# Message summation: the per-tile waits before the TensorE matmuls move to the sync engine, with a precomputed slot table

A Trainium2 kernel in raw Bass, reviewed for correctness before it was run.

## The reference

~~~python
import numpy as np
import jax
import jax.numpy as jnp
def _softmax(x, axis=-1):
    return jax.nn.softmax(x, axis=axis)
def _gelu(x):
    return jax.nn.gelu(x, approximate=True)
def _silu(x):
    return jax.nn.silu(x)
def _sigmoid(x):
    return jax.nn.sigmoid(x)
def _layernorm(x, axis=-1, eps=1e-05):
    m = jnp.mean(x, axis=axis, keepdims=True)
    v = jnp.var(x, axis=axis, keepdims=True)
    return (x - m) / jnp.sqrt(v + eps)
def _scatter_add(tgt, idx, src, axis=0):
    return tgt.at[idx].add(src)
def _segment_sum(src, seg, n):
    return jax.ops.segment_sum(src, seg, n)
kernel_name = 'mk_gnn_ffn_d1_gnn_r8_1947c7'
def setup_inputs(seed: int=0):
    np.random.seed(seed)
    _w = jnp.asarray
    def _rec_inputs():
        import jax
        import jax.numpy as jnp
        _gk = jax.random.key(seed)
        x = -6.415e-05 + 1 * jax.random.normal(jax.random.fold_in(_gk, 1), (2500, 512), jnp.float32)
        src = jax.random.randint(jax.random.fold_in(_gk, 2), (40000,), 0, 2500, jnp.int32)
        dst = jax.random.randint(jax.random.fold_in(_gk, 3), (40000,), 0, 2500, jnp.int32)
        _o = jnp.argsort(dst, stable=True)
        src = src[_o]
        dst = dst[_o]
        return (x, src, dst)
    x, src, dst = _rec_inputs()
    def _L0_gnn_setup():
        import jax, jax.numpy as jnp
        import numpy as np
        N = 2500
        E = 40000
        F_IN = 512
        HEADS = 8
        D = 64
        ALPHA = 0.2
        EPS = 1e-16
        def _gat_forward(x, edge_index, W_e, W_r, a):
            src = edge_index[0]
            dst = edge_index[1]
            h_e = jnp.einsum('nf,hfd->hnd', x, W_e)
            h_r = jnp.einsum('nf,hfd->hnd', x, W_r)
            a_src, a_dst, a_dif, a_abs, a_prd = jnp.split(a, 5, axis=1)
            s_src = jnp.einsum('hnd,hd->hn', h_e, a_src)[:, src]
            s_dst = jnp.einsum('hnd,hd->hn', h_e, a_dst)[:, dst]
            hr_src = h_r[:, src]
            hr_dst = h_r[:, dst]
            diff = hr_dst - hr_src
            score = s_src + s_dst + jnp.einsum('hed,hd->he', diff, a_dif) + jnp.einsum('hed,hd->he', jnp.abs(diff), a_abs) + jnp.einsum('hed,hd->he', hr_src * hr_dst, a_prd)
            alpha = jax.nn.leaky_relu(score, negative_slope=ALPHA)
            alpha_t = alpha.T
            m = jax.ops.segment_max(alpha_t, src, num_segments=N)
            ex = jnp.exp(alpha_t - m[src])
            denom = jax.ops.segment_sum(ex, src, num_segments=N)[src]
            att = ex / (denom + EPS)
            msg = att[:, :, None] * jnp.transpose(h_e[:, dst], (1, 0, 2))
            out = jax.ops.segment_sum(msg, src, num_segments=N)
            return out.reshape(N, HEADS * D)
        key = jax.random.key(seed)
        k1, k2, k3, k4, k5 = jax.random.split(key, 5)
        x = jax.random.normal(k1, (N, F_IN), dtype=jnp.float32)
        edge_index = jax.random.randint(k2, (2, E), 0, N, dtype=jnp.int64)
        s_w = np.sqrt(2.0 / (F_IN + D))
        W_e = jax.random.normal(k3, (HEADS, F_IN, D), dtype=jnp.float32) * s_w
        W_r = jax.random.normal(k4, (HEADS, F_IN, D), dtype=jnp.float32) * s_w
        s_a = np.sqrt(2.0 / (1 + 5 * D))
        a = jax.random.normal(k5, (HEADS, 5 * D), dtype=jnp.float32) * s_a
        return {'x': x, 'edge_index': edge_index, 'W_e': W_e, 'W_r': W_r, 'a': a}
    _L0_gnn_all = _L0_gnn_setup()
    _L0_gnn_in = {k: v for k, v in _L0_gnn_all.items() if k in ('W_e', 'W_r', 'a')}
    del _L0_gnn_all
    def _L0_ffn_setup():
        import jax, jax.numpy as jnp
        import numpy as np
        B, L, D, H, E, K = (8, 1024, 512, 256, 8, 2)
        SCALE = 0.02
        key = jax.random.key(seed)
        ks = jax.random.split(key, 6)
        return {'x': jax.random.normal(ks[0], (B, L, D), dtype=jnp.float32), 'Wg': jax.random.normal(ks[1], (D, E), dtype=jnp.float32) * SCALE, 'W1': jax.random.normal(ks[2], (E, D, H), dtype=jnp.float32) * SCALE, 'b1': jax.random.normal(ks[3], (E, H), dtype=jnp.float32) * SCALE, 'W2': jax.random.normal(ks[4], (E, H, D), dtype=jnp.float32) * SCALE, 'b2': jax.random.normal(ks[5], (E, D), dtype=jnp.float32) * SCALE}
    _L0_ffn_all = _L0_ffn_setup()
    _L0_ffn_in = {k: v for k, v in _L0_ffn_all.items() if k in ('Wg', 'W1', 'b1', 'W2', 'b2')}
    del _L0_ffn_all
    return {'x': x, 'src': src, 'dst': dst, 'L0_gnn_W_e': _L0_gnn_in['W_e'], 'L0_gnn_W_r': _L0_gnn_in['W_r'], 'L0_gnn_a': _L0_gnn_in['a'], 'L0_ffn_Wg': _L0_ffn_in['Wg'], 'L0_ffn_W1': _L0_ffn_in['W1'], 'L0_ffn_b1': _L0_ffn_in['b1'], 'L0_ffn_W2': _L0_ffn_in['W2'], 'L0_ffn_b2': _L0_ffn_in['b2']}
def reference(x, src, dst, L0_gnn_W_e, L0_gnn_W_r, L0_gnn_a, L0_ffn_Wg, L0_ffn_W1, L0_ffn_b1, L0_ffn_W2, L0_ffn_b2):
    import jax
    import jax.numpy as jnp
    def _L0_gnn_ref(x, edge_index, W_e, W_r, a):
        import jax, jax.numpy as jnp
        import numpy as np
        N = 2500
        E = 40000
        F_IN = 512
        HEADS = 8
        D = 64
        ALPHA = 0.2
        EPS = 1e-16
        def _gat_forward(x, edge_index, W_e, W_r, a):
            src = edge_index[0]
            dst = edge_index[1]
            h_e = jnp.einsum('nf,hfd->hnd', x, W_e)
            h_r = jnp.einsum('nf,hfd->hnd', x, W_r)
            a_src, a_dst, a_dif, a_abs, a_prd = jnp.split(a, 5, axis=1)
            s_src = jnp.einsum('hnd,hd->hn', h_e, a_src)[:, src]
            s_dst = jnp.einsum('hnd,hd->hn', h_e, a_dst)[:, dst]
            hr_src = h_r[:, src]
            hr_dst = h_r[:, dst]
            diff = hr_dst - hr_src
            score = s_src + s_dst + jnp.einsum('hed,hd->he', diff, a_dif) + jnp.einsum('hed,hd->he', jnp.abs(diff), a_abs) + jnp.einsum('hed,hd->he', hr_src * hr_dst, a_prd)
            alpha = jax.nn.leaky_relu(score, negative_slope=ALPHA)
            alpha_t = alpha.T
            m = jax.ops.segment_max(alpha_t, src, num_segments=N)
            ex = jnp.exp(alpha_t - m[src])
            denom = jax.ops.segment_sum(ex, src, num_segments=N)[src]
            att = ex / (denom + EPS)
            msg = att[:, :, None] * jnp.transpose(h_e[:, dst], (1, 0, 2))
            out = jax.ops.segment_sum(msg, src, num_segments=N)
            return out.reshape(N, HEADS * D)
        return _gat_forward(x, edge_index, W_e, W_r, a)
    def _L0_ffn_ref(x, Wg, W1, b1, W2, b2):
        import jax, jax.numpy as jnp
        import numpy as np
        B, L, D, H, E, K = (8, 1024, 512, 256, 8, 2)
        SCALE = 0.02
        b, l, d = x.shape
        xt = x.reshape(-1, d)
        T = xt.shape[0]
        gate = jax.nn.softmax(xt @ Wg, axis=-1)
        topv, topi = jax.lax.top_k(gate, K)
        topv = topv / (jnp.sum(topv, axis=-1, keepdims=True) + 1e-06)
        scores = jnp.zeros((T, E), dtype=xt.dtype).at[jnp.arange(T)[:, None], topi].set(topv)
        out = jnp.zeros_like(xt)
        for e in range(E):
            h = jax.nn.gelu(xt @ W1[e] + b1[e], approximate=False)
            ye = h @ W2[e] + b2[e]
            out = out + ye * scores[:, e:e + 1]
        return out.reshape(b, l, d)
    edge_index = jnp.stack([src, dst])
    x = x + _L0_gnn_ref(_layernorm(x, axis=-1), edge_index, L0_gnn_W_e, L0_gnn_W_r, L0_gnn_a)
    x = x + _L0_ffn_ref(_layernorm(x, axis=-1)[None], L0_ffn_Wg, L0_ffn_W1, L0_ffn_b1, L0_ffn_W2, L0_ffn_b2)[0]
    return x
_drawn_inputs = setup_inputs
def setup_inputs(seed=0):
    import zlib
    import numpy as np
    out = dict(_drawn_inputs(seed))
    spreads = {}
    factors = {'L0_ffn_b1': 25.5, 'L0_ffn_b2': 4.487}
    for name, (base, spread) in spreads.items():
        noise = np.random.default_rng([zlib.crc32(name.encode()), seed]).standard_normal(out[name].shape)
        drawn = base * np.exp(spread * noise) if base else spread * noise
        out[name] = jnp.asarray(drawn.astype(out[name].dtype))
    for name, factor in factors.items():
        out[name] = (out[name] * factor).astype(out[name].dtype)
    return out
~~~

## The kernel before

This version passed the check below.

Parts that the change does not touch are left out, as marked.

~~~python
from contextlib import ExitStack
import concourse.bass as bass
from concourse import mybir
F32 = mybir.dt.float32
BF16 = mybir.dt.bfloat16
I32 = mybir.dt.int32
U32 = mybir.dt.uint32
ALU = mybir.AluOpType
ACT = mybir.ActivationFunctionType
AX_X = mybir.AxisListType.X
P = 128
N = 2500
F = 512
NB = -(-N // P)
TAIL = N - (NB - 1) * P
HEADS = 8
D = F // HEADS
CH = F // P
E = 40000
EROWS = 80
EC = E // EROWS
Q = 336
GT = 4
G = Q // GT
STRIPS = 14
TG = G // STRIPS
SQ = Q // STRIPS
L = SQ * P
LC = GT * P
TW = F + HEADS
RADIX = 4096
PAD = RADIX - 1
TOP = (NB * P - 1) * RADIX + PAD
SLOPE = 0.2
EPS = 1e-5
BIG = 1.0e30
EXPERTS = 8
HID = 256
HCH = HID // P
NT = (2 * N + EXPERTS * (P - 1)) // P
STAT_ENDS = (8, 15, NB)
STAT_PARTS = (slice(0, 4), slice(4, 12), slice(12, NB))
RING, FLAT, LRING, SOON = 5, 3, 4, 1
ORDER = [(tg, st) for tg in range(TG) for st in range(STRIPS)]
KEY_TURNS = ((16, "r", 0), (16, "e", 2), (18, "r", 0), (18, "e", 3))
assert EROWS * EC == E and Q * P >= E + (NB - 1) * (P - 1) and STRIPS * TG == G and EROWS <= 96 and EC <= F
AHEAD = 6
HOME = GT * TW + F
WIDE_AT = (GT - 1) * TW
ROWS_ROOM = 2 * CH * LC * 2 + (RING - FLAT) * HOME
SLOTS = 2
HW = D + 1
# ... lines 53 to 59 left out
class Space:
    def __init__(self, nc, ctx):
        self.nc, self.ctx = nc, ctx
    def sb(self, name, shape, dt=F32):
        return self.ctx.enter_context(self.nc.sbuf_tensor(name, shape, dt))
    def ps(self, name, shape, dt=F32):
        return self.ctx.enter_context(self.nc.psum_tensor(name, shape, dt))
# ... lines 67 to 84 left out
def project_and_sort(nc, k, sem, x, src, dst, we, wr, a, table_d, both_d, he_d, local_d):
    x_sb, hrs = k["x_sb"], k["hrs"]
    XB, SB, XT, AR = 6, 6, 4, 4
    with ExitStack() as ctx:
# ... lines 89 to 192 left out
        def on_gpsimd(pool):
# ... lines 194 to 204 left out
            link(pool.iota(number_i, pattern=[[1, F]], base=0, channel_multiplier=0))
            pool.tensor_copy(number[:, :], number_i).then_inc(number_made, 1)
            pool.wait_ge(number_made, 1)
            pool.tensor_copy(k["iota"][:, :], number_i[:, 0:P]).then_inc(number_made, 1)
            pool.wait_ge(ident_made, 1)
            link(pool.tensor_scalar(minus_bf[:, :], k["ident"][:, :], -1.0, None, ALU.mult))
            pool.nop().then_inc(ident_made, 1)
            link(pool.tensor_copy(k["ident_bf"][:, :], k["ident"][:, :]))
            link(pool.memset(shift[:, :], 0.0))
# ... lines 214 to 222 left out
            for t in range(TG + 1):
                link(pool.affine_select(out=k["pick"][:, t, :, 0:STRIPS, :], in_=k["pick"][:, t, :, 0:STRIPS, :],
                                        compare_op=ALU.not_equal, fill=1.0, base=-t,
                                        pattern=[[0, CH], [-TG, STRIPS], [0, 2]], channel_multiplier=1))
            pool.nop().then_inc(ident_made, 1)
            for b in range(0, NB, 2):
                pool.wait_ge(row_ready, b // 2 + 1)
# ... lines 230 to 238 left out
            for n in range(SOON):
                tg, st = ORDER[n]
                q = (st * TG + tg) * GT
                for t in range(GT):
                    wide = t == GT - 1
                    pool.indirect_dma_start(k["gd"][:, n, t * TW:HOME if wide else (t + 1) * TW], None, both_d if wide else table_d,
                                            bass.IndirectOffsetOnAxis(ap=k["target"][:, q + t:q + t + 1], axis=0)).then_inc(k["rows_in"][n], 16)
        def on_scalar(act):
            act.dma_start(a_all[:, :, 0:3 * D], a[:, 0:3 * D].partition_broadcast(P)).then_inc(ain, 16)
# ... lines 248 to 324 left out
        def on_tensor(pe):
            def turn(b):
                pe.wait_ge(xn_ready, b + 1)
                if b >= 2:
# ... lines 329 to 332 left out
            def project_r(b):
# ... lines 334 to 336 left out
                for c in range(CH):
# ... lines 338 to 340 left out
                    if c == CH - 1:
                        done.then_inc(hr_done, 1)
                    key_point(b, "r", c)
            def project_e(b):
# ... lines 345 to 348 left out
                for c in range(CH):
                    done = pe.matmul(e_ps[:, b % 2, :], xt[:, b % XT, c, :], w_e[:, c, :], start=(c == 0), stop=(c == CH - 1))
                    if c == CH - 1:
                        done.then_inc(he_done, 1)
                    key_point(b, "e", c)
            def project_lin(b):
# ... lines 355 to 402 left out
        def on_vector(dve):
# ... lines 404 to 478 left out
            def come_back(n):
                dve.nop().then_inc(key_out, 1)
                dve.wait_ge(key_turned, n + 1)
                link(dve.tensor_copy(key[at[0]][:, :], k_ps[:, :]))
# ... lines 483 to 546 left out
            for m in (6, 7):
# ... lines 548 to 553 left out
                if m == 6:
                    finish(7)
            dve.nop().then_inc(key_out, 1)
            finish(8)
            finish(9)
# ... lines 559 to 564 left out
            link(dve.scalar_tensor_tensor(k["target"][:, :], pad_b, float(-PAD), part_b, ALU.mult, ALU.add))
            dve.nop().then_inc(extracted, 1)
            link(dve.tensor_copy(whole, turn_in[:, :]))
            link(dve.tensor_scalar(part, whole, PAD, None, ALU.bitwise_and))
# ... lines 569 to 571 left out
            link(dve.scalar_tensor_tensor(k["local_rows"][:, :], is_pad, float(P), part, ALU.mult, ALU.add))
            dve.nop().then_inc(extracted, 1)
            link(dve.tensor_scalar(part, whole, 12, None, ALU.logical_shift_right))
            link(dve.scalar_tensor_tensor(segment[:, :], part, 2.0, is_pad, ALU.mult, ALU.add))
            dve.nop().then_inc(key_out, 1)
            mark(dve.tensor_tensor(k["runs"][:, 1:F], segment[:, 1:F], segment[:, 0:F - 1], ALU.is_equal))
            split_lins()
# ... lines 579 to 584 left out
            dve.wait_ge(k["dve_chain"].sem, k["dve_chain"].count)
            dve.nop().then_inc(extracted, 1)
        return dict(sync=on_sync, gpsimd=on_gpsimd, scalar=on_scalar, tensor=on_tensor, vector=on_vector)
def score_edges(nc, k, sem, a, table_d, both_d, local_d, he_d, early_d):
    PICK_AT, LEAD_AT = 2, 2 + TG + 1
    hrs, lins, att = k["hrs"], k["lins"], k["att"]
    raw, heads, cin = k["raw_a"], k["heads"], k["cin"]
    with ExitStack() as ctx:
# ... lines 593 to 631 left out
        def on_sync(sp):
# ... lines 633 to 637 left out
            for n in range(LRING, G):
                tg, st = order[n]
                sp.wait_ge(hots, n - LRING + 1)
                sp.dma_start(spread[:, n % LRING, :], local_d[st * TG + tg, :].partition_broadcast(P)).then_inc(locs[n % LRING], 16)
                keep_early(n - LRING)
# ... lines 643 to 652 left out
        def on_gpsimd(pool):
            for n in range(SOON, G):
# ... lines 655 to 661 left out
                for t in range(GT):
                    wide = t == GT - 1
                    pool.indirect_dma_start(home_of(n)[:, t * TW:HOME if wide else (t + 1) * TW], None, both_d if wide else table_d,
                                            bass.IndirectOffsetOnAxis(ap=k["target"][:, q + t:q + t + 1], axis=0)).then_inc(got[r], 16)
            for j in range(FLAT, RING):
                pool.wait_ge(early_out[j], 16 * len(range(j, G, RING)))
# ... lines 668 to 670 left out
            for n in range(AHEAD):
                q = message_tile(n)
                for t in range(GT - 1):
                    pool.indirect_dma_start(k["msg_rows"][:, n, t * F:(t + 1) * F], None, he_d,
                                            bass.IndirectOffsetOnAxis(ap=k["target"][:, q + t:q + t + 1], axis=0)).then_inc(k["msg_rows_in"][n], 16)
        def on_vector(dve):
            link = k["dve_chain"].on(dve)
            mark = k["dve_chain"].mark
            def one_hot(n):
                dve.wait_ge(locs[n % LRING], 16 * (n // LRING + 1))
                dve.tensor_scalar(hot[:, n % 2, :], spread[:, n % LRING, :], k["line"][:, :], None, ALU.is_equal).then_inc(hots, 1)
            def subtract(n, t):
                if t == 0:
# ... lines 684 to 731 left out
            for n in range(G + 2):
# ... lines 733 to 744 left out
                if n < G:
                    subtract(n, 2)
                if inside(n - 1):
                    times(n - 1, 1)
                if n < G:
                    subtract(n, 3)
                    add_lin(n)
                if inside(n - 1):
                    times(n - 1, 2)
                if 0 <= n - LEAD_AT < TG:
                    lead_penalties(n - LEAD_AT)
                for step in range(4):
                    if n >= STRIPS + 4 + step and (n - 4 - step) % STRIPS == 0 and n - 4 - step < G:
                        strip_scores((n - 4 - step) // STRIPS - 1, step)
            dve.memset(k["none"][:, :], 0.0)
            dve.tensor_scalar(k["turn_i"][:, :], k["tile_block_i"][0:1, :], -1.0, float(NB), ALU.mult, ALU.add)
            link(dve.tensor_scalar(k["not_before"][:, :], k["tile_block_i"][:, :], k["line"][:, :], float(NB - 1), ALU.add, ALU.is_ge))
            dve.nop().then_inc(k["ends_counted"], 1)
            dve.tensor_reduce(k["through"][:, :], k["not_before"][:, :], AX_X, ALU.add).then_inc(k["ends_counted"], 1)
            for step in range(4):
                strip_scores(TG - 1, step)
            dve.wait_ge(k["dve_chain"].sem, k["dve_chain"].count)
            mark(dve.tensor_copy(ends[:, 1:2], fw[:, L - 1:L]))
            link(dve.tensor_reduce(ends[:, 3:4], fpart[:, :], AX_X, ALU.max))
            dve.nop().then_inc(ask, 1)
            dve.wait_ge(rows_up, 1)
            link(dve.tensor_copy(hm[:, :, :, :, :].rearrange("p n c h s -> p (n c) h s"),
                                 lin_row[0:1, :].rearrange("p (x s h) -> p x h s", s=16, h=2)))
            flat = lambda t, n: t[:, n, :, :, :].rearrange("p c h s -> p (c h s)")
            mark(dve.tensor_tensor_scan(flat(run, 0), flat(hm, 0), flat(hm, 1), -BIG, ALU.add, ALU.max))
            link(dve.tensor_tensor_scan(flat(run, 1)[:, ::-1], flat(hm, 2)[:, ::-1], flat(hm, 3)[:, ::-1], -BIG,
                                        ALU.add, ALU.max))
            mark(dve.tensor_copy(cin[:, 0, :, 1:16, :].rearrange("p c s h -> p c h s"), run[:, 0, :, :, 0:15]))
            link(dve.tensor_copy(cin[:, 1, :, 0:15, :].rearrange("p c s h -> p c h s"), run[:, 1, :, :, 1:16]))
            dve.nop().then_inc(ask, 1)
            dve.wait_ge(cols_down, 1)
            mark(dve.tensor_tensor(carry[:, 0:1], pen[:, 0:1], gs_ps[:, 0, 0:1], ALU.add))
# ... lines 782 to 789 left out
        def on_tensor(pe):
            pe.wait_ge(k["extracted"], 3)
            def pick(t):
                n = t + PICK_AT
                i = use(n, 0) - 1
                pe.wait_ge(dready, i - 2)
                width = LC if t < TG else 1
                pe.matmul(gs_ps[:, i % 3, 0:width], k["pick"][:, t, :, :, :].rearrange("p c s h -> p (c s h)"),
                          k["runs"][:, 0:width], start=True, stop=True).then_inc(picked, 1)
            def blocks_of(n):
# ... lines 800 to 805 left out
            def fetch(n, t, blk):
                pe.wait_ge(hots, n + 1)
                if use(n, t) >= 3:
                    pe.wait_ge(dready, use(n, t) - 2)
# ... lines 810 to 815 left out
                pe.matmul(lin_ps[:, n % 2, t * 3 * HEADS:(t + 1) * 3 * HEADS], h,
                          lins[:, bass.ds(blk, 1), :, :].rearrange("p a i f -> p (a i f)"),
                          start=True, stop=True).then_inc(gathered, 1)
            def turn(n, c):
                pe.wait_ge(dready, use(n, GT - 1) + 1)
                if CH * n + c >= 2:
# ... lines 822 to 904 left out
def sum_messages(nc, k, sem, x, he_d, early_d, wg, xn_d):
    RING, ROWS = 4, AHEAD
    GB = 4
    LAST = STAT_ENDS[-2]
    COPIED_BY_DVE = (NB - 3, NB - 1)
    by_dve = lambda b: sum(c <= b for c in COPIED_BY_DVE)
    x_sb, acc, att = k["x_sb"], k["acc"], k["att"]
    accs = acc.rearrange("p (b h w) -> p b h w", h=HEADS, w=HW)
    st = k["st"]
    with ExitStack() as ctx:
        s = Space(nc, ctx)
        g = k["msg_rows"].rearrange("p r (t c h d) -> p r t c h d", t=GT, c=CH, h=2)
        msg = s.sb("msg", [P, RING, GT * HEADS * HW])
        msgs = msg[:, :, :].rearrange("p r (t c h w) -> p r t c h w", t=GT, c=CH, h=2)
        halves = msg[:, :, :].rearrange("p r (t j w) -> p r t j w", t=GT, j=2)
        hot = s.sb("hot", [P, RING, GT, P])
        small = k["rows"][:, ROWS * GT * F:]
        rden = small[:, 0:NB * HEADS].rearrange("p (b h) -> p b h", h=HEADS)
        mv = s.sb("mv2", [P, NB, 2])
# ... lines 924 to 926 left out
        rstd = s.sb("rstd2", [P, NB])
        through_i = s.sb("tiles_through_i", [1, P], I32)
        wg_sb = small[:, NB * HEADS:NB * HEADS + CH * 32].rearrange("p (c e) -> p c e", c=CH)
        sum_parts = small[:, NB * HEADS + CH * 32:NB * HEADS + CH * 32 + 32]
        lt = hot[:, 0:2, :, :].rearrange("p r t n -> p r (t n)")
        xn = k["rows"][:, 0:NB * F].rearrange("p (b f) -> p b f", f=F)
        xt = msg[:, 0:2, 0:CH * GB * P].rearrange("p r (c n) -> p r c n", c=CH)
        m_ps = s.ps("m_ps", [P, SLOTS, 2, F])
        t_ps = s.ps("t_ps2", [P, 2, F])
        g_ps = s.ps("g_ps", [P, NB, EXPERTS])
        l_ps = m_ps[:, 0, :, :]
        half_of = lambda ap: ap.rearrange("p (j h) w -> p j (h w)", j=2)
        hots, summed = sem("m_weights_then_hots"), sem("m_tiles_summed_and_one")
        made = sem("m_made")
        got = k["msg_rows_in"]
        xback, clear = sem("x_back"), sem("x_tail_clear")
        freed, evacuated, ends_turned, ends_ready = sem("slot_free"), sem("block_out"), sem("ends_turned"), sem("ends_ready")
        turn_i, through, none, ends_counted = k["turn_i"], k["through"], k["none"], k["ends_counted"]
        att_turned, att_kept = k["att_turned"], k["att_kept"]
        rden_ready, scaled, xadd, stats = sem("rden_ready"), sem("acc_scaled"), sem("x_added"), sem("stats2")
        rready, rdone, normed, wgin, gate_made = sem("var_ready2"), sem("root_done2"), sem("norm_ready2"), sem("wg_in"), sem("gate_constants")
        xn_ready, xn_late, tp, xt_ready, gated = sem("xn_ready2"), sem("xn_late"), sem("x_turned2"), sem("xt_ready2"), sem("gated")
        scaled_act, xt_late = sem("acc_scaled_by_act"), sem("xt_ready_by_dve")
        SCALED_BY_ACT = (2, 4, 7, 9, 12, 14)
        logit, kept = sem("logit_parts_done"), sem("logit_parts_kept")
        first_tile = message_tile
        loaded = k["msg_row_loaded"]
        rows_landed = lambda n: 16 * (GT - 1) * (n // ROWS + 1)
        row_loaded = lambda n: 16 * (n // ROWS + 1)
        slot_of = lambda o: (o + 1) % SLOTS
        block_at = lambda i: NB - 1 - i
        FIRST = NB - SLOTS
        def wait_normal(eng, b):
            if b < LAST:
                eng.wait_ge(xn_ready, b + 1)
            else:
                eng.wait_ge(xn_late, b - LAST + 1)
        def on_sync(sp):
            for n in range(AHEAD, G):
                r, lo = n % ROWS, first_tile(n) // GT * P
                sp.wait_ge(made, GT * (n - ROWS + 1))
                sp.dma_start(g[:, r, GT - 1, :, :, :].rearrange("p c h d -> p (c h d)"), early_d[lo:lo + P, :]).then_inc(loaded[r], 16)
                b = n - 2 * AHEAD
                if 0 <= b < NB:
                    if b == NB - 1:
                        sp.wait_ge(clear, 1)
                    rows = P if b < NB - 1 else TAIL
                    sp.dma_start(x_sb[0:rows, b, :], x[b * P:b * P + rows, :]).then_inc(xback, 16)
                if b == NB:
                    sp.wait_ge(gate_made, 1)
                    sp.dma_start(wg_sb[:, :, 0:EXPERTS], wg.rearrange("(c p) e -> p c e", p=P)).then_inc(wgin, 16)
            for b in range(0, NB, 2):
                wait_normal(sp, b + 1)
                if b + 1 >= LAST > b:
                    wait_normal(sp, b)
                lo = block_at(b + 1)
# ... lines 983 to 985 left out
        def on_gpsimd(pool):
# ... lines 987 to 989 left out
            for c in range(CH):
                pool.affine_select(out=sum_parts[:, :], in_=sum_parts[:, :], compare_op=ALU.not_equal, fill=1.0,
                                   base=-32 * c, pattern=[[-1, 32]], channel_multiplier=1).then_inc(gate_made, 1)
                pool.wait_ge(gate_made, c + 3)
            for n in range(AHEAD, G):
                r, q = n % ROWS, first_tile(n)
                pool.wait_ge(made, GT * (n - ROWS + 1))
                for t in range(GT - 1):
                    pool.indirect_dma_start(g[:, r, t, :, :, :].rearrange("p c h d -> p (c h d)"), None, he_d,
                                            bass.IndirectOffsetOnAxis(ap=k["target"][:, q + t:q + t + 1], axis=0)).then_inc(got[r], 16)
            pool.wait_ge(rden_ready, 1)
            for b in range(NB):
                if b in SCALED_BY_ACT:
                    continue
                if b >= FIRST:
                    pool.wait_ge(rden_ready, 2)
                row = accs[:, b, :, 0:D]
                pool.tensor_tensor(row, row, bcast(rden[:, b, :], 2, D), ALU.mult).then_inc(scaled, 1)
        def on_scalar(act):
            act.wait_ge(ends_ready, 1)
            for o in range(NB):
                end = act.value_load(through_i[0:1, o:o + 1], min_val=1, max_val=Q + 1)
                act.wait_ge(summed, end)
                sums = m_ps[:, slot_of(o), :, 0:HEADS // 2 * HW]
                act.copy(half_of(accs[:, o, :, :]), sums).then_inc(evacuated, 1)
                if o + SLOTS < NB:
                    act.wait_ge(evacuated, o + 1)
                    act.copy(sums, none[:, :].unsqueeze(2).to_broadcast([P, 2, HEADS // 2 * HW])).then_inc(freed, 1)
            def take_root(n):
                act.wait_ge(rready, n + 1)
                cols = slice(0 if n == 0 else STAT_ENDS[n - 1], STAT_ENDS[n])
                act.activation(root[:, cols], var[:, cols], ACT.Sqrt).then_inc(rdone, 1)
            def normalise(b):
                act.wait_ge(normed, 1 + sum(b >= end for end in STAT_ENDS))
                act.activation(xn[:, block_at(b), :], x_sb[:, block_at(b), :], ACT.Identity, bias=move[:, b:b + 1],
# ... lines 1025 to 1055 left out
        def on_vector(dve):
# ... lines 1057 to 1059 left out
            dve.wait_ge(att_kept, TG - 1)
            for o in range(SLOTS):
                dve.memset(m_ps[:, slot_of(o), :, 0:HEADS // 2 * HW], 0.0).then_inc(freed, 1)
            def weigh(n, t):
                r, tg, strip = n % RING, (G - 1 - n) % TG, (G - 1 - n) // TG
                weight = att[:, tg * GT + t, :, strip, :]
                if 0 < GT * n + GT - 1 - t < GT * (AHEAD + 2):
                    dve.wait_ge(made, GT * n + GT - 1 - t)
                dve.tensor_tensor(msgs[:, r, t, :, :, 0:D], g[:, n % ROWS, t, :, :, :], bcast(weight, 3, D),
                                  ALU.mult).then_inc(made, 1)
            for n in range(G):
                r, tg, strip = n % RING, (G - 1 - n) % TG, (G - 1 - n) // TG
                if n >= RING:
                    dve.wait_ge(summed, GT * (n - RING + 1) + 1)
                q = first_tile(n)
                if n < TG:
                    dve.wait_ge(att_kept, n + 1)
                dve.tensor_tensor(hot[:, r, :, :], bcast(k["iota"][:, :], 1, GT), bcast(k["local"][:, q:q + GT], 2, P),
                                  ALU.is_equal).then_inc(hots, 1)
                dve.tensor_copy(msgs[:, r, :, :, :, D], att[:, tg * GT:(tg + 1) * GT, :, strip, :]).then_inc(hots, 1)
                dve.wait_ge(got[n % ROWS], rows_landed(n))
                dve.wait_ge(loaded[n % ROWS], row_loaded(n))
                for t in range(GT - 1, -1, -1):
                    weigh(n, t)
                if n == 1:
                    dve.memset(x_sb[:, NB - 1, :], 0.0).then_inc(clear, 1)
                if n == 0:
                    dve.wait_ge(ends_turned, 1)
                    dve.tensor_scalar(through_i[:, :], g_ps[0:1, 0:P // EXPERTS, :].rearrange("p b e -> p (b e)"), 1.0, None,
                                      ALU.add).then_inc(ends_ready, 1)
            for n, part in enumerate((slice(0, FIRST), slice(FIRST, NB))):
                dve.wait_ge(evacuated, part.stop)
                flat = rden[:, part, :].rearrange("p b h -> p (b h)")
                link(dve.tensor_scalar(rden[:, part, :], accs[:, part, :, D], 1e-16, None, ALU.add))
                dve.reciprocal(flat, flat).then_inc(rden_ready, 1)
            dve.wait_ge(xback, 16 * NB)
            def settle(n):
                cols = slice(0 if n == 0 else STAT_ENDS[n - 1], STAT_ENDS[n])
                dve.wait_ge(rdone, n + 1)
                settle_roots(dve, link, mv[:, cols, 0], var[:, cols], root[:, cols], rstd[:, cols],
                             move[:, cols]).then_inc(normed, 1)
            begun = 0
            for b in range(NB + 1):
                if b < NB:
                    if b in SCALED_BY_ACT:
# ... lines 1105 to 1121 left out
                    begun = b
            settle(len(STAT_ENDS) - 1)
            dve.wait_ge(normed, len(STAT_ENDS))
            for b in range(LAST, NB):
                dve.tensor_scalar(xn[:, block_at(b), :], x_sb[:, block_at(b), :], mv[:, b, 0:1], rstd[:, b:b + 1],
                                  ALU.subtract, ALU.mult).then_inc(xn_late, 1)
            for b in COPIED_BY_DVE:
                dve.wait_ge(tp, b + 1)
                dve.wait_ge(logit, b // GB - 1)
                dve.tensor_copy(xt[:, b // GB % 2, :, b % GB * P:(b % GB + 1) * P],
                                t_ps[:, b % 2, :].rearrange("p (c n) -> p c n", c=CH)).then_inc(xt_late, 1)
            dve.wait_ge(gated, NB // GB)
            dve.tensor_copy(k["logits"][:, :, :], g_ps[:, :, :])
        def on_tensor(pe):
            pe.wait_ge(ends_counted, 2)
            pe.transpose(g_ps[0:1, 0:P // EXPERTS, :].rearrange("p b e -> p (b e)"), through[:, :], k["ident"][:, :]).then_inc(ends_turned, 1)
            pe.nop().then_inc(summed, 1)
            for n in range(G):
                r, q = n % RING, first_tile(n)
                _, turn = nc.values_load_multi_w_load_instructions(
                    turn_i[0:1, q:q + GT], engines=[mybir.EngineType.PE], min_val=1, max_val=NB)
                for t in range(GT - 1, -1, -1):
                    i = GT * n + GT - 1 - t
                    pe.wait_ge(freed, turn[t])
                    pe.wait_ge(hots, 2 * (n + 1))
                    pe.wait_ge(made, i + 1)
                    for j in range(2):
                        last = pe.matmul(m_ps[:, bass.ds(turn[t] & (SLOTS - 1), 1), j, 0:HEADS // 2 * HW].rearrange("p a f -> p (a f)"),
                                         hot[:, r, t, :], halves[:, r, t, j, :], start=False, stop=True, skip_group_check=True)
                    last.then_inc(summed, 1)
            def wait_turned(b):
                pe.wait_ge(xt_ready, b + 1 - by_dve(b))
                if by_dve(b):
                    pe.wait_ge(xt_late, by_dve(b))
            def logits(group):
                wait_turned((group + 1) * GB - 1)
                if group >= 2:
                    pe.wait_ge(kept, group - 1)
                for c in range(CH):
                    last = pe.matmul(l_ps[32 * c:32 * (c + 1), group % 2, :], wg_sb[:, c, :], xt[:, group % 2, c, :],
                                     start=True, stop=True, tile_position=(0, 32 * c), skip_group_check=True)
                last.then_inc(logit, 1)
            def turn_back(group):
                pe.wait_ge(kept, group + 1)
                for t in range(GB):
                    last = pe.matmul(g_ps[:, block_at(group * GB + t), :], lt[:, group % 2, t * P:(t + 1) * P], sum_parts[:, 0:EXPERTS],
                                     start=True, stop=True, skip_group_check=True)
                last.then_inc(gated, 1)
            pe.wait_ge(wgin, 16)
            pe.wait_ge(gate_made, CH + 2)
            for b in range(NB):
# ... lines 1173 to 1175 left out
                for c in range(CH):
                    last = pe.transpose(t_ps[:, b % 2, c * P:(c + 1) * P], xn[:, block_at(b), c * P:(c + 1) * P], k["ident"][:, :])
                last.then_inc(tp, 1)
                if b % GB == 0 and b >= GB:
# ... lines 1180 to 1185 left out
def route(nc, k, sem, w1, b1, w2, b2):
    with ExitStack() as ctx:
# ... lines 1188 to 1245 left out
        with nc.Block() as block:
# ... lines 1247 to 1307 left out
            def _(dve):
# ... lines 1309 to 1321 left out
                link(dve.tensor_tensor(g[:, :, :], lg[:, :, :], ex3(v3[:, :]), ALU.mult))
                def pick(src, n):
                    m = mask[:, n, :, :]
                    link(dve.tensor_reduce(best[:, n, :], src[:, :, :], AX_X, ALU.max))
# ... lines 1326 to 1397 left out
def experts(nc, k, sem, xn_d, pairs_d):
    R = 4
    w1, w2, b1, b2 = k["w1_sb"], k["w2_sb"], k["b1_sb"], k["b2_sb"]
    with ExitStack() as ctx:
# ... lines 1402 to 1432 left out
        def on_gpsimd(pool):
            def gather(n, r):
                if isinstance(n, int) and n < R:
                    where = k["slots"].bitcast(U32)[:, n, 0:1]
                else:
                    pool.tensor_copy(token[:, r:r + 1], k["slots"][:, bass.ds(n, 1), 0]).then_inc(gix, 1)
                    pool.wait_ge(gix, n - R + 1)
                    pool.nop(nofuse=True)
                    where = token[:, r:r + 1]
                pool.indirect_dma_start(xr[:, r, :], None, xn_d,
                                        bass.IndirectOffsetOnAxis(ap=where, axis=0)).then_inc(got[r], 16)
            def scatter(n, r, i):
                if not (isinstance(i, int) and i == 0):
                    pool.wait_ge(y_out[r], 16 * i)
                pool.tensor_copy(pair[:, r:r + 1], k["slots"][:, bass.ds(n, 1), 1]).then_inc(six, 1)
                pool.wait_ge(six, n + 1)
                pool.wait_ge(y_ready, n + 1)
# ... lines 1450 to 1469 left out
        def on_tensor(pe):
            def turn(n, r, i):
                j = r % 2
                pe.wait_ge(got[r], 16 * i + 16)
# ... lines 1474 to 1510 left out
        def on_scalar(act):
            act.wait_ge(k["weights_in"], 16 * (2 * EXPERTS + 1))
            def step(n, r, i):
                j = r % 2
                known = isinstance(n, int)
                if not (known and n >= NT):
                    e = expert_of(n, mybir.EngineType.Activation)
                    if not (known and n < 2):
                        act.wait_ge(up_done, n - 1)
                    act.copy(up_w[:, j, :, :], w1[:, bass.ds(e, 1), :, :].rearrange("p a c h -> p (a c) h")).then_inc(up_ready, 1)
                    act.wait_ge(turned, n + 1)
                    act.copy(xt[:, j, :, :], xt_ps[:, j, :].rearrange("p (c n) -> p c n", c=CH)).then_inc(xtr, 1)
# ... lines 1523 to 1532 left out
        def on_vector(dve, add_lower_rows):
            dve.wait_ge(k["weights_in"], 16 * (2 * EXPERTS + 1))
            def step(n, r, i):
                j = r % 2
                known = isinstance(n, int)
                if not (known and (n == 0 or n > NT)):
                    e = expert_of(n - 1, mybir.EngineType.DVE)
                    if not (known and n < 3):
                        dve.wait_ge(ht_ready, n - 2)
                    dve.tensor_copy(bias[:, 1 - j, :], b1[:, bass.ds(e, 1), :].rearrange("p a h -> p (a h)")).then_inc(bias_ready, 1)
                if not (known and n < 2):
                    e = expert_of(n - 2, mybir.EngineType.DVE)
# ... lines 1545 to 1548 left out
                    dve.tensor_tensor(y[:, q, :], y_ps[:, j, :],
                                      b2[:, bass.ds(e, 1), :].rearrange("p a f -> p (a f)"), ALU.add).then_inc(y_ready, 1)
            for n in range(2 * R):
                step(n, n % R, n // R)
# ... lines 1553 to 1561 left out
def combine(nc, k, sem, y_out, depth, pairs_d, out):
    x_sb, high = k["x_sb"], k["high_rows"]
    G, AHEAD_BLOCKS, PAIR = 4, 6, 2
    TENSOR = (6, 10, 14, 17)
    OWN = [b for b in range(NB) if b not in TENSOR]
# ... lines 1567 to 1570 left out
    PARTS = (0, 4, 7, 11, IN_W1, 17, NB - 1)
# ... lines 1572 to 1579 left out
    DIAGS = 2 * len(TENSOR)
# ... lines 1581 to 1585 left out
    def on_sync(sp):
# ... lines 1587 to 1594 left out
        def tiles_stored(c):
            for r in range(depth):
                sp.wait_ge(y_out[r], done[c][r])
        tiles_stored(0)
        for n in range(len(PARTS) - 1):
# ... lines 1600 to 1621 left out
    def on_scalar(act):
        for i, b in enumerate(TENSOR):
            for c in range(2):
                act.activation(diag[:, i, c, :], k["ident"][:, :], ACT.Copy, scale=k["share"][:, c, b:b + 1]).then_inc(kept, 1)
        for i, b in enumerate(TENSOR):
            act.wait_ge(weighed, i + 1)
# ... lines 1628 to 1654 left out
def kernel_body(nc, x, src, dst, we, wr, a, wg, w1, b1, w2, b2, out):
    dram = lambda name, shape, dt: nc.dram_tensor(name, shape, dt, kind="Internal").ap()
# ... lines 1657 to 1663 left out
    with ExitStack() as ctx:
        s = Space(nc, ctx)
        sem = lambda name: ctx.enter_context(nc.semaphore(name))
        k = dict(
            ident=s.sb("ident", [P, P]), ident_bf=s.sb("ident_bf", [P, P], BF16),
            iota=s.sb("iota", [P, P]),
            line=s.sb("line", [P, 1]), st=s.sb("st_x", [P, NB, 6]), x_sb=s.sb("x_sb", [P, NB, F]),
# ... lines 1671 to 1674 left out
        with ExitStack() as graph:
            e = Space(nc, graph)
            room = e.sb("room", [P, NB * 3 * F // 2])
            k.update(
                target=e.sb("target", [P, Q], U32), local=e.sb("local", [P, Q]), tile_block_i=e.sb("tile_block_i", [P, Q], I32),
                hrs=room[:, :].bitcast(BF16).rearrange("p (b t f) -> p b t f", b=NB, t=3),
                acc=room[:, 0:NB * HEADS * HW],
                att=room[:, NB * HEADS * HW:NB * HEADS * HW + SQ * CH * 32].rearrange("p (t c s h) -> p t c s h", t=SQ, c=CH, h=2),
            )
            k["rows"] = e.sb("rows", [P, ROWS_ROOM])
            k["msg_rows"] = k["rows"][:, 0:AHEAD * GT * F].rearrange("p (r w) -> p r w", r=AHEAD)
            k["msg_rows_in"] = [sem(f"m_rows_in{r}") for r in range(AHEAD)]
            k["msg_row_loaded"] = [sem(f"m_row_loaded{r}") for r in range(AHEAD)]
            with ExitStack() as scoring:
                e = Space(nc, scoring)
                k.update(
                    pick=e.sb("pick", [P, TG + 1, CH, 16, 2], BF16),
                    lins=e.sb("lins", [P, NB, 3, HEADS], BF16),
                    runs=e.sb("runs", [P, F], BF16),
                    raw_a=e.sb("raw_a", [P, 2, CH]), heads=e.sb("heads", [P, 62]),
                    cin=e.sb("cin", [1, 2, CH, 16, 2]),
                    through=e.sb("tiles_through", [P, 1]), none=e.sb("no_sums", [P, 1]),
                    ends_counted=sem("turns_then_ends_counted"),
                )
                flat = k["x_sb"][:, :, :].rearrange("p b f -> p (b f)")
                rows_end = FLAT * HOME
                k["gd"] = flat[:, 0:rows_end].rearrange("p (r w) -> p r w", r=FLAT)
                k["spread"] = flat[:, rows_end + LC:rows_end + LC + LRING * LC // 2].bitcast(BF16).rearrange("p (r j) -> p r j", r=LRING)
                locals_at = rows_end + LC + LRING * LC // 2
                k["local_rows"] = flat[:, locals_at:locals_at + F // 2].bitcast(BF16)
                k["not_before"] = flat[:, locals_at + F // 2:locals_at + F // 2 + Q]
                k["turn_i"] = k["pick"].rearrange("p t c s h -> p (t c s h)").bitcast(I32)[0:1, 0:Q]
                k["rows_in"], k["locals_in"] = [sem(f"rows_in{j}") for j in range(RING)], [sem(f"locals_in{j}") for j in range(LRING)]
                sort_on = project_and_sort(nc, k, sem, x, src, dst, we, wr, a, table_d, both_d, he_d, local_d)
                score_on = score_edges(nc, k, sem, a, table_d, both_d, local_d, he_d, early_d)
                messages_on = sum_messages(nc, k, sem, x, he_d, early_d, wg, xn_d)
                with nc.Block() as block:
                    @block.sync
                    def _(sp):
                        sort_on["sync"](sp)
                        score_on["sync"](sp)
                        messages_on["sync"](sp)
                    @block.gpsimd
                    def _(pool):
                        sort_on["gpsimd"](pool)
                        score_on["gpsimd"](pool)
                        messages_on["gpsimd"](pool)
# ... lines 1722 to 1737 left out
        k["high_rows"] = s.sb("high_rows", [P, NB, F])
        k["tiles_done"] = s.sb("tiles_done", [P, 2, 4], I32)
        k["weights_in"] = sem("expert_weights_then_low_rows_in")
        with ExitStack() as ffn:
            w = Space(nc, ffn)
            k.update(
                slots=w.sb("slots", [P, NT, 2], I32),
                tile_expert=w.sb("tile_expert", [P, NT], I32),
                w1_sb=w.sb("w1_sb", [P, EXPERTS, CH, HID]), w2_sb=w.sb("w2_sb", [P, EXPERTS, HCH, F]),
# ... lines 1747 to 1771 left out
_INS = ['x', 'src', 'dst', 'L0_gnn_W_e', 'L0_gnn_W_r', 'L0_gnn_a', 'L0_ffn_Wg', 'L0_ffn_W1', 'L0_ffn_b1', 'L0_ffn_W2', 'L0_ffn_b2']
_OUTS = [((N, F), 'float32')]
def kernel(**inputs):
# ... lines 1775 to 1780 left out
    for name in _INS:
        a = _np.ascontiguousarray(inputs[name])
        arrays[f"in_{name}_dram"] = a
        args.append(nc.dram_tensor(f"in_{name}_dram", a.shape, _mybir.dt.from_np(a.dtype), kind="ExternalInput").ap())
    for i, (shape, dtype) in enumerate(_OUTS):
        dt = _mybir.dt.from_np(_np.dtype(dtype))
        args.append(nc.dram_tensor(f"out_{i}_dram", shape, dt, kind="ExternalOutput").ap())
# ... lines 1788 to 1792 left out
~~~

## The change

TensorE used to wait on three semaphores and compute a slot from a register before every message tile. The sync engine now does that waiting: it loads each group's turns, waits for the hot matrix, the weighted messages and a free accumulator slot, then raises one semaphore, `opened`. TensorE waits on `opened` alone and reads a precomputed slot number from `slot_i`. The turns are written in place over row 0 of `tile_block_i`, the slots take the old place in `pick`, and two small semaphores merge into `ends`, so the semaphore count stays the same.

~~~diff
--- before.py
+++ after.py
@@ -756,10 +756,11 @@
                 for step in range(4):
                     if n >= STRIPS + 4 + step and (n - 4 - step) % STRIPS == 0 and n - 4 - step < G:
                         strip_scores((n - 4 - step) // STRIPS - 1, step)
             dve.memset(k["none"][:, :], 0.0)
-            dve.tensor_scalar(k["turn_i"][:, :], k["tile_block_i"][0:1, :], -1.0, float(NB), ALU.mult, ALU.add)
             link(dve.tensor_scalar(k["not_before"][:, :], k["tile_block_i"][:, :], k["line"][:, :], float(NB - 1), ALU.add, ALU.is_ge))
+            link(dve.tensor_scalar(k["turn_i"], k["turn_i"], -1.0, float(NB), ALU.mult, ALU.add))
+            dve.tensor_scalar(k["slot_i"][:, :], k["turn_i"], SLOTS - 1, None, ALU.bitwise_and)
             dve.nop().then_inc(k["ends_counted"], 1)
             dve.tensor_reduce(k["through"][:, :], k["not_before"][:, :], AX_X, ALU.add).then_inc(k["ends_counted"], 1)
             for step in range(4):
                 strip_scores(TG - 1, step)
@@ -939,10 +940,10 @@
         hots, summed = sem("m_weights_then_hots"), sem("m_tiles_summed_and_one")
         made = sem("m_made")
         got = k["msg_rows_in"]
         xback, clear = sem("x_back"), sem("x_tail_clear")
-        freed, evacuated, ends_turned, ends_ready = sem("slot_free"), sem("block_out"), sem("ends_turned"), sem("ends_ready")
-        turn_i, through, none, ends_counted = k["turn_i"], k["through"], k["none"], k["ends_counted"]
+        freed, evacuated, ends, opened = sem("slot_free"), sem("block_out"), sem("ends_turned_then_ready"), sem("tile_may_be_summed")
+        turn_i, slot_i, through, none, ends_counted = k["turn_i"], k["slot_i"], k["through"], k["none"], k["ends_counted"]
         att_turned, att_kept = k["att_turned"], k["att_kept"]
         rden_ready, scaled, xadd, stats = sem("rden_ready"), sem("acc_scaled"), sem("x_added"), sem("stats2")
         rready, rdone, normed, wgin, gate_made = sem("var_ready2"), sem("root_done2"), sem("norm_ready2"), sem("wg_in"), sem("gate_constants")
         xn_ready, xn_late, tp, xt_ready, gated = sem("xn_ready2"), sem("xn_late"), sem("x_turned2"), sem("xt_ready2"), sem("gated")
@@ -961,11 +962,23 @@
                 eng.wait_ge(xn_ready, b + 1)
             else:
                 eng.wait_ge(xn_late, b - LAST + 1)
         def on_sync(sp):
-            for n in range(AHEAD, G):
+            def open_group(n):
+                q = first_tile(n)
+                _, turn = nc.values_load_multi_w_load_instructions(
+                    turn_i[0:1, q:q + GT], engines=[mybir.EngineType.SP], min_val=1, max_val=NB)
+                sp.wait_ge(hots, 2 * (n + 1))
+                for t in range(GT - 1, -1, -1):
+                    sp.wait_ge(made, GT * n + GT - t)
+                    sp.wait_ge(freed, turn[t])
+                    sp.nop().then_inc(opened, 1)
+            for done in range(G):
+                open_group(done)
+                n = done + ROWS
+                if n >= G:
+                    continue
                 r, lo = n % ROWS, first_tile(n) // GT * P
-                sp.wait_ge(made, GT * (n - ROWS + 1))
                 sp.dma_start(g[:, r, GT - 1, :, :, :].rearrange("p c h d -> p (c h d)"), early_d[lo:lo + P, :]).then_inc(loaded[r], 16)
                 b = n - 2 * AHEAD
                 if 0 <= b < NB:
                     if b == NB - 1:
@@ -1005,9 +1018,9 @@
                     pool.wait_ge(rden_ready, 2)
                 row = accs[:, b, :, 0:D]
                 pool.tensor_tensor(row, row, bcast(rden[:, b, :], 2, D), ALU.mult).then_inc(scaled, 1)
         def on_scalar(act):
-            act.wait_ge(ends_ready, 1)
+            act.wait_ge(ends, 2)
             for o in range(NB):
                 end = act.value_load(through_i[0:1, o:o + 1], min_val=1, max_val=Q + 1)
                 act.wait_ge(summed, end)
                 sums = m_ps[:, slot_of(o), :, 0:HEADS // 2 * HW]
@@ -1083,11 +1096,11 @@
                     weigh(n, t)
                 if n == 1:
                     dve.memset(x_sb[:, NB - 1, :], 0.0).then_inc(clear, 1)
                 if n == 0:
-                    dve.wait_ge(ends_turned, 1)
+                    dve.wait_ge(ends, 1)
                     dve.tensor_scalar(through_i[:, :], g_ps[0:1, 0:P // EXPERTS, :].rearrange("p b e -> p (b e)"), 1.0, None,
-                                      ALU.add).then_inc(ends_ready, 1)
+                                      ALU.add).then_inc(ends, 1)
             for n, part in enumerate((slice(0, FIRST), slice(FIRST, NB))):
                 dve.wait_ge(evacuated, part.stop)
                 flat = rden[:, part, :].rearrange("p b h -> p (b h)")
                 link(dve.tensor_scalar(rden[:, part, :], accs[:, part, :, D], 1e-16, None, ALU.add))
@@ -1133,21 +1146,19 @@
             dve.wait_ge(gated, NB // GB)
             dve.tensor_copy(k["logits"][:, :, :], g_ps[:, :, :])
         def on_tensor(pe):
             pe.wait_ge(ends_counted, 2)
-            pe.transpose(g_ps[0:1, 0:P // EXPERTS, :].rearrange("p b e -> p (b e)"), through[:, :], k["ident"][:, :]).then_inc(ends_turned, 1)
+            pe.transpose(g_ps[0:1, 0:P // EXPERTS, :].rearrange("p b e -> p (b e)"), through[:, :], k["ident"][:, :]).then_inc(ends, 1)
             pe.nop().then_inc(summed, 1)
             for n in range(G):
                 r, q = n % RING, first_tile(n)
-                _, turn = nc.values_load_multi_w_load_instructions(
-                    turn_i[0:1, q:q + GT], engines=[mybir.EngineType.PE], min_val=1, max_val=NB)
+                _, slot = nc.values_load_multi_w_load_instructions(
+                    slot_i[0:1, q:q + GT], engines=[mybir.EngineType.PE], min_val=0, max_val=SLOTS - 1,
+                    skip_runtime_bounds_check_because="a tile's slot is the lowest bit of a number")
                 for t in range(GT - 1, -1, -1):
-                    i = GT * n + GT - 1 - t
-                    pe.wait_ge(freed, turn[t])
-                    pe.wait_ge(hots, 2 * (n + 1))
-                    pe.wait_ge(made, i + 1)
+                    pe.wait_ge(opened, GT * n + GT - t)
                     for j in range(2):
-                        last = pe.matmul(m_ps[:, bass.ds(turn[t] & (SLOTS - 1), 1), j, 0:HEADS // 2 * HW].rearrange("p a f -> p (a f)"),
+                        last = pe.matmul(m_ps[:, bass.ds(slot[t], 1), j, 0:HEADS // 2 * HW].rearrange("p a f -> p (a f)"),
                                          hot[:, r, t, :], halves[:, r, t, j, :], start=False, stop=True, skip_group_check=True)
                     last.then_inc(summed, 1)
             def wait_turned(b):
                 pe.wait_ge(xt_ready, b + 1 - by_dve(b))
@@ -1702,9 +1713,10 @@
                 k["spread"] = flat[:, rows_end + LC:rows_end + LC + LRING * LC // 2].bitcast(BF16).rearrange("p (r j) -> p r j", r=LRING)
                 locals_at = rows_end + LC + LRING * LC // 2
                 k["local_rows"] = flat[:, locals_at:locals_at + F // 2].bitcast(BF16)
                 k["not_before"] = flat[:, locals_at + F // 2:locals_at + F // 2 + Q]
-                k["turn_i"] = k["pick"].rearrange("p t c s h -> p (t c s h)").bitcast(I32)[0:1, 0:Q]
+                k["turn_i"] = k["tile_block_i"][0:1, :]
+                k["slot_i"] = k["pick"].rearrange("p t c s h -> p (t c s h)").bitcast(I32)[0:1, 0:Q]
                 k["rows_in"], k["locals_in"] = [sem(f"rows_in{j}") for j in range(RING)], [sem(f"locals_in{j}") for j in range(LRING)]
                 sort_on = project_and_sort(nc, k, sem, x, src, dst, we, wr, a, table_d, both_d, he_d, local_d)
                 score_on = score_edges(nc, k, sem, a, table_d, both_d, local_d, he_d, early_d)
                 messages_on = sum_messages(nc, k, sem, x, he_d, early_d, wg, xn_d)
~~~

## The check

The check is the build for the chip, then a run in the instruction-level simulator with its race detector on. The run must end, and the outputs must be finite and agree with the reference within bounds. The ways it can end:

A. it passes
B. a data race: two accesses to the same memory (SBUF, PSUM or DRAM) that nothing orders, a PSUM bank conflict among them
C. a semaphore race: a wait that different increments can meet, or an increment or clear that is not ordered with a wait and can change what the wait sees
D. deadlock or hang: instructions wait on each other for ever, whether the build finds the cycle, the simulator stops, or the run times out
E. NaN or inf turns up in an output or on the way
F. wrong values: finite, but they differ from the reference by more than the check allows
G. a read of memory that was never written or still holds another tile's data, or an access out of bounds
H. the build refuses the kernel: no space, an operand or instruction that the hardware rules do not allow, or a check of the builder such as low-precision accumulation
I. the chip stops the program with an error

## The review, before the run

**Turns: DVE writes, SP reads (riskiest).** DVE writes `k["turn_i"]` after the scoring loop and publishes it through `ends_counted`. The nop raises that to 1 and the `tensor_reduce` raises it to 2. TensorE still opens with `pe.wait_ge(ends_counted, 2)`, so its load of `slot_i` is ordered.

SP is a new reader of the turns. `open_group(0)` runs `values_load_multi_w_load_instructions(turn_i[0:1, q:q + GT], engines=[mybir.EngineType.SP], ...)` as its first instruction. Its first wait, `sp.wait_ge(hots, 2 * (n + 1))`, comes after the load. No `sp.wait_ge(ends_counted, 1)` was added to `on_sync`.

From group 1 on the load is ordered, because SP has by then seen `hots` and `made` from DVE instructions that follow the turn write. Group 0 has only what SP waited for at the end of `score_edges`. The visible part there waits on scoring's `hots` and issues DMAs. The hidden tail must also load the first AHEAD wide rows, so it has to wait until the work buffers are free.

A wait on the last score matmul would be enough for those buffers. It would not cover the turn write, which DVE issues after its last product. Unless that tail waits on `ends_counted` or on another signal raised behind the turn write, DVE's write and SP's read of `tile_block_i[0:1]` are unordered. Timing probably gives SP the new values, but the race detector needs an ordering.

**In-place turns.** `not_before` reads all of `tile_block_i` and is linked before the overwrite. The turn write is linked before `slot_i` reads it. The second of these links is needed: the Trainium skill's "VectorE: DVE Perf Modes" says a same-engine read-after-write is not safe without a semaphore.

TensorE presumably loads blocks from the same row while scoring. Its last load precedes the lin matmuls of group G-1, and DVE consumes those in `add_lin` before the overwrite. That looks ordered.

**`slot_i`.** The write is unlinked, but the later `tensor_reduce` raises `ends_counted` to 2, and DVE finishes in order. The old code relied on the same for `none`. Space: `pick` holds 7·4·32 = 896 bf16, or 448 int32, against 336 needed.

**Slot values.** turn = 20 − block is 1..20, and turn & 1 equals `slot_of(o)` = (o+1)%2 with o = turn−1. The bounds 0..1 are right.

**`opened` counts.** SP raises it once per tile, t from 3 to 0, after `made >= GT*n + GT - t`. TensorE waits for `GT*n + GT - t`. For n=0 both run 1,2,3,4, and the last value is 336. Only SP increments it.

**Deadlock.** Group m opens only when `freed >= turn`. That needs the block two turns earlier evacuated, and its tiles all come earlier in the same order. DVE at group n needs the row DMA issued after `open_group(n-6)`, which needs DVE only through n-6. ACT needs `ends >= 2`, which DVE gives during n=0. No cycle.

**Row reuse.** The DMA for n = done+6 follows `made >= GT*done+GT`, the old threshold. The last six groups `continue` without a DMA. The `clear` and `gate_made` cases keep their n.

**`ends`.** TensorE's increment gives 1, DVE waits for it and then gives 2, and ACT waits for 2. The order is unambiguous.

**PSUM.** ACT's clearing of a slot reaches TensorE through `freed`, SP and `opened`. The two slots lie in different banks. Accumulation flags are unchanged, and so is the arithmetic.

**Build.** SP already waits on the values `done[c][r]` in `combine`. The bitwise AND is on int32. The `skip_runtime_bounds_check_because` argument is new to this load.

The place that deserves least trust is the group 0 load in `open_group`.

A 0.40, B 0.48, C 0.02, D 0.03, E 0.01, F 0.02, G 0.01, H 0.02, I 0.01.

Forecast: B

## The result

The version failed with a data race.

~~~text
RaceCondition: Single-core race (core 0)
READ(tile_block_i) without proper synchronization with prior op WRITE(tile_block_i) which is DVE instruction #1419, but this READ is only synchronized with DVE instructions through #1416.
Prior Instruction I-32319 : DVE TensorScalarPtr wait:S[dve_chain]>=429 out=[dt.int32@tile_block_i_set:[[336, 1], [1, 336]]] in=[dt.int32@tile_block_i_set:[[336, 1], [1, 336]], -1, 20] op0=AluOpType.mult reverse0=False op1=AluOpType.add reverse1=False apply_transpose=False is_tensor_scalar_addr=False is_scalar_tensor_tensor=False is_tensor_tensor_scan=False negate_second_output=False  update:S[dve_chain]++1
Current Instruction I-489 :  SP TensorLoad out=[R[SP_tmp_load_tile_block_i_485], R[SP_tmp_load_tile_block_i_486], R[SP_tmp_load_tile_block_i_487], R[SP_tmp_load_tile_block_i_488]] in=[dt.int32@tile_block_i_set+332:[[336, 1], [1, 4]]] 
~~~

## The repair

A later version passed the same check. Against the failing version:

~~~diff
--- before.py
+++ after.py
@@ -966,18 +966,19 @@
             def open_group(n):
                 q = first_tile(n)
                 _, turn = nc.values_load_multi_w_load_instructions(
                     turn_i[0:1, q:q + GT], engines=[mybir.EngineType.SP], min_val=1, max_val=NB)
                 sp.wait_ge(hots, 2 * (n + 1))
                 for t in range(GT - 1, -1, -1):
                     sp.wait_ge(made, GT * n + GT - t)
                     sp.wait_ge(freed, turn[t])
                     sp.nop().then_inc(opened, 1)
+            sp.wait_ge(ends_counted, 1)
             for done in range(G):
                 open_group(done)
                 n = done + ROWS
                 if n >= G:
                     continue
                 r, lo = n % ROWS, first_tile(n) // GT * P
                 sp.dma_start(g[:, r, GT - 1, :, :, :].rearrange("p c h d -> p (c h d)"), early_d[lo:lo + P, :]).then_inc(loaded[r], 16)
                 b = n - 2 * AHEAD
                 if 0 <= b < NB:
~~~

## Why

The cause is in `on_sync` of `sum_messages`. The change gives the sync engine a new job, and the first instruction of that job is a load. `open_group` starts with `values_load_multi_w_load_instructions(turn_i[0:1, q:q + GT], engines=[mybir.EngineType.SP], min_val=1, max_val=NB)`. Its first wait, `sp.wait_ge(hots, 2 * (n + 1))`, stands after that load. Nothing printed in front of `for done in range(G):` waits for the DVE instruction that makes the turns.

That instruction is `link(dve.tensor_scalar(k["turn_i"], k["turn_i"], -1.0, float(NB), ALU.mult, ALU.add))`. Since `k["turn_i"]` is now `k["tile_block_i"][0:1, :]`, it reads and writes row 0 of `tile_block_i`. The tool names it as the prior write: `out=[dt.int32@tile_block_i_set:[[336, 1], [1, 336]]]`, with constants -1 and 20.

The read is an SP `TensorLoad` of four values at offset 332. In group 0, `G - 1 - n` is 83, so the strip is 83 // 6 = 13 and the column is 83 % 6 = 5. By the layout used elsewhere, `(st * TG + tg) * GT` gives (13·6 + 5)·4 = 332. The body of `message_tile` is left out, but the number agrees: this is the first load of the first group.

The message says that the write is DVE #1419 and that the read is "only synchronized with DVE instructions through #1416". SP therefore carried some ordering over from scoring, and that ordering stopped short. In code order, the memset of `k["none"]`, the `not_before` instruction and the turn write are the last three instructions up to and including the write. That fits #1417 to #1419 if nops and waits carry no number. Which wait gave #1416 is in lines left out.

Before the change this order existed on another engine. TensorE loaded the turns after `pe.wait_ge(ends_counted, 2)`. The change moved the load to SP and left the wait with TensorE, which still needs it for `slot_i` and `through`. A wait made by one engine does not by itself order another.

Only the first trip is exposed. Within `open_group(0)`, SP waits on `hots` and `made`, which DVE raises in `sum_messages` after the turn write. Every later load follows those waits.

The repair is one line, `sp.wait_ge(ends_counted, 1)`, before the loop. DVE raises `ends_counted` to 1 with the nop behind the turn write, and to 2 with the `tensor_reduce`. Value 1 is enough for SP, because SP reads the turns and neither `slot_i` nor `through`. The later version passed with this as the only changed line. By the check it is a cure: the load now waits for the nop behind its producer.

The new home of the turns in `tile_block_i` is not what lost the order. A load by SP from the old place in `pick` would have lacked the same wait (not run). The merged semaphore `ends`, the counts of `opened` and the slot table are the same in the version that passed.

The evidence does not show which values SP actually loaded, nor the body of `link`, on which the nop's covering the turn write depends. It also does not show how much time separates the two instructions in a run.

## On a chip

It could do harm: the Trainium skill's "Trainium Architecture — The Big Picture" says that engines run in parallel and synchronize only through semaphores, so nothing forces SP to see the turns. By the code, a stale load yields block numbers: if the first group's tiles lie in block 19, SP would wait for `freed` to reach 19 while it is 2, and the next increments need sums that TensorE may not start until SP opens them, which is a hang. Whether the chip's timing would ever let SP load that early is not shown.

## The review in hindsight

The forecast of B was right, and it named the exact place: "The place that deserves least trust is the group 0 load in `open_group`." The deciding step was to follow each reader of the turns to its own wait. That found that TensorE kept `pe.wait_ge(ends_counted, 2)` and that "No `sp.wait_ge(ends_counted, 1)` was added to `on_sync`."

The review then weighed what the hidden end of SP's scoring code could cover. It argued that a wait on the last score matmul "would not cover the turn write, which DVE issues after its last product." The tool's gap, through #1416 against #1419, agrees with this, though the wait that gave #1416 is not printed. It also limited the fault to the first trip, and the repair, a single wait ahead of the loop, agrees with that. No real flaw shows. The remaining doubt, 0.40 on a pass, rested on lines that are left out.

## What to carry to other kernels

When a read of a shared buffer moves from one engine to another, look for the producer's semaphore in the new engine's own stream; the wait that stays with the old engine does not by itself order the new one. Check the first trip of the loop by itself, since waits that stand after the load in the body order only the loads of later trips. A register load is a memory read too, and it must stand after a wait, an explicit drain or a barrier that orders it behind the write of its table.
